# A change to a kernel

A Trainium2 kernel in raw Bass. Each change is traced through the code before it is run; then its result is given, and at the end why.

## The inputs

The reference program's inputs, by name, type and shape:

~~~text
x: float32 [2, 1024, 256]
cond_1024: float32 [2, 256]
mask_BxS_bf1: bool [2, 1024]
L0_cond_norm_g: float32 [256]
L0_cond_norm_b: float32 [256]
L0_cond_Wq: float32 [256, 256]
L0_cond_bq: float32 [256]
L0_cond_Wk: float32 [256, 256]
L0_cond_bk: float32 [256]
L0_cond_Wv: float32 [256, 256]
L0_cond_bv: float32 [256]
L0_cond_emb_W: float32 [256, 512]
L0_cond_emb_b: float32 [512]
L0_cond_sn_g: float32 [256]
L0_cond_sn_b: float32 [256]
L0_cond_out_W: float32 [256, 256]
L0_cond_out_b: float32 [256]
L1_cond_ln_g: float32 [256]
L1_cond_ln_b: float32 [256]
L1_cond_Wg: float32 [256, 256]
L1_cond_bg: float32 [256]
L1_cond_Wb: float32 [256, 256]
L1_cond_bb: float32 [256]
L1_cond_Wqkv: float32 [768, 256]
L1_cond_bqkv: float32 [768]
L1_cond_Wp: float32 [256, 256]
L1_cond_bp: float32 [256]
L1_cond_W1: float32 [1024, 256]
L1_cond_b1: float32 [1024]
L1_cond_W2: float32 [256, 1024]
L1_cond_b2: float32 [256]
L2_cond_norm1_w: float32 [256]
L2_cond_film1_w: float32 [256, 512]
L2_cond_film1_b: float32 [512]
L2_cond_q_w: float32 [256, 256]
L2_cond_q_b: float32 [256]
L2_cond_k_w: float32 [256, 256]
L2_cond_k_b: float32 [256]
L2_cond_v_w: float32 [256, 256]
L2_cond_v_b: float32 [256]
L2_cond_proj_w: float32 [256, 256]
L2_cond_proj_b: float32 [256]
L2_cond_norm2_w: float32 [256]
L2_cond_film2_w: float32 [256, 512]
L2_cond_film2_b: float32 [512]
L2_cond_mlp_w1: float32 [256, 1024]
L2_cond_mlp_b1: float32 [1024]
L2_cond_mlp_w2: float32 [1024, 256]
L2_cond_mlp_b2: float32 [256]
L3_cond_wq: float32 [256, 256]
L3_cond_bq: float32 [256]
L3_cond_wk: float32 [256, 256]
L3_cond_bk: float32 [256]
L3_cond_wv: float32 [256, 256]
L3_cond_bv: float32 [256]
L3_cond_wo: float32 [256, 256]
L3_cond_bo: float32 [256]
L3_cond_ln1_g: float32 [256]
L3_cond_ln1_b: float32 [256]
L3_cond_ada1_w: float32 [256, 512]
L3_cond_ada1_b: float32 [512]
L3_cond_ln2_g: float32 [256]
L3_cond_ln2_b: float32 [256]
L3_cond_ada2_w: float32 [256, 512]
L3_cond_ada2_b: float32 [512]
L3_cond_ff_w1: float32 [256, 1024]
L3_cond_ff_b1: float32 [1024]
L3_cond_ff_w2: float32 [1024, 256]
L3_cond_ff_b2: float32 [256]
~~~

## The kernel

This version passes the check below. Parts that the changes do not touch are left out, as marked.

~~~python
from contextlib import ExitStack
import numpy as np
import concourse.bass as bass
from concourse import mybir
F32 = mybir.dt.float32
BF16 = mybir.dt.bfloat16
U8 = mybir.dt.uint8
ACT = mybir.ActivationFunctionType
ALU = mybir.AluOpType
AX = mybir.AxisListType
P = 128
B = 2
T = 1024
D = 256
H = 16
HD = D // H
NH = B * H
CC = D // P
NT = B * T // P
TT = T // P
CW = 512
NC = B * T // CW
CT = CW // P
CPB = T // CW
FF = 4 * D
FC = FF // P
PARTS = 3
Q_PARTS = (0, 0, 0, 1, 1, 2)
K_PARTS = (0, 1, 2, 0, 1, 0)
ROW_MASK = HD * len(Q_PARTS)
ROW_MAX = ROW_MASK + 1
MAX_ROWS = ROW_MASK + 1
EXP_ROWS = ROW_MASK + 3
LDS = 4
SITES = ("l0_out", "l1", "l3_attn", "l3_mlp", "l2_attn", "l2_mlp")
AB = {n: i for i, n in enumerate(SITES)}
AB["l0_in"] = len(SITES)
NS = len(SITES)
# ... lines 39 to 50 left out
ROWS = ["bq0", "bv0", "ob0", "gate0", "gate1", "bv1", "bp1", "bg1", "bb1", "lng1", "lnb1",
# ... lines 52 to 54 left out
def build(nc, ins, out):
    ctx = ExitStack()
    with ctx:
        def sb(name, shape, dt=F32):
            return ctx.enter_context(nc.sbuf_tensor(name, shape, dt))
# ... lines 60 to 63 left out
        S = Sems()
# ... lines 65 to 67 left out
        HEADED = ("l1", "l3")
        NQK = 2 * CC * NC
        TURNED = tuple(n for n in NORMS if n != "l1_post")
        COUNTS = {
            "xh": (NORMS, NC), "transposed": (TURNED, 2 * NC), "h": (TURNED, 2 * NC),
            "pre": (ADDS, NC), "out": (ADDS, 2 * NC), "x": (ADDS, 2 * NC),
            "hid": (("l2", "l3"), FC * NC), "gelu": (("l2", "l3"), FC * NC),
# ... lines 75 to 82 stand in the diff
        for n in ("out_used", "max_turned", "max_split", "max_copied", "max_min", "max_hi"):
            COUNTS[n] = (HEADED, NH)
# ... lines 85 to 92 left out
        def at(name, stage, value):
            stages, per_stage = COUNTS[name]
            return S[name], value + stages.index(stage) * per_stage
        X = sb("X", [P, NT, D])
        hT = sb("hT", [P, CC, B * T])
        xh = sb("xh", [P, 2, CT, D])
        arena = sb("arena", [P, 4 * NT * D])
        aux = sb("aux", [P, NT * D])
# ... lines 101 to 104 left out
        wM = sb("wM", [P, 8, CC * D])
        cols = sb("cols", [P, NCOL])
        rows = sb("rows", [P, len(ROWS), D])
# ... lines 108 to 114 left out
        ab = sb("ab", [P, NS + 1, 2, CC, B])
        abrow = sb("abrow", [P, B, 2, D])
# ... lines 117 to 129 left out
        Vc = sb("Vc", [P, 2, 2 * HD, TT])
        OE = sb("OE", [P, 2, 256])
# ... lines 132 to 138 stand in the diff
        maskb = arena[:, 3 * Q4 + 2304:3 * Q4 + 2816].bitcast(BF16)
        kTs = arena[:, 0:Q4].rearrange("p (m t) -> p m t", m=CC)
        q_sb = arena[:, Q4:2 * Q4].rearrange("p (n d) -> p n d", d=D)
# ... lines 142 to 150 left out
        QS = arena[:, 0:Q4 // 2].bitcast(BF16).rearrange("p (s t) -> p s t", s=LDS)
        KS = arena[:, Q4 // 2:Q4].bitcast(BF16).rearrange("p (s t) -> p s t", s=LDS)
        PT = arena[:, Q4:2 * Q4].rearrange("p (s t) -> p s t", s=4)
# ... lines 154 to 160 stand in the diff
        PT4 = arena[:, 3 * Q4:].rearrange("p (k q) -> p k q", k=TT)
        P2 = work[:, :, :].rearrange("p (s h) t -> p s (h t)", s=2)
        G = arena[:, 0:2 * FC * CW].rearrange("p (s f t) -> p s f t", s=2, f=FC)
        wM1 = wM[:, 0:4, :].rearrange("p a b -> p (a b)").rearrange("p (k n) -> p k n", k=CC)
        wM2 = wM[:, 4:8, :].rearrange("p a b -> p (a b)").rearrange("p (f d) -> p f d", f=FC)
        PQK = nc.dram_tensor("pqk", (2, NH, HD, PARTS, T), BF16, kind="Internal").ap()
        OD = nc.dram_tensor("od", (NH, 2 * HD, T), F32, kind="Internal").ap()
        RD = nc.dram_tensor("rd", (NH, T), F32, kind="Internal").ap()
        MD = nc.dram_tensor("md", (NH, T), BF16, kind="Internal").ap()
        PS = ctx.enter_context(nc.psum_tensor("PS", [P, 8, CW], F32))
        def bank(i):
            return PS[:, i, :]
# ... lines 173 to 176 left out
        ready = {
            "l0_in": lambda e, c: e.wait_ge(S[f"x_{c}"], 16),
            "l0_out": lambda e, c: e.wait_ge(S["l0_y"], 2 * c + 2),
            "l1": lambda e, c: e.wait_ge(*at("x", "l0", 2 * c + 2)),
            "l1_post": lambda e, c: e.wait_ge(*at("x", "l1a", 2 * c + 2)),
            "l2_attn": lambda e, c: e.wait_ge(S["x_l1"], c + 1),
            "l2_mlp": lambda e, c: e.wait_ge(*at("x", "l2a", 2 * c + 2)),
# ... lines 184 to 188 left out
        def norm_stats(dve, site, src, c):
            ready[site](dve, c)
            for k in range(CT):
                n = CT * c + k
                nc.vector.bn_stats(stats[:, n, :], src[:, n, :]).then_inc(S["stats"], 1)
            done = NT * ORDER.index(site) + CT * (c + 1)
            dve.wait_ge(S["stats"], done)
            for k in range(CT):
                n = CT * c + k
                last = nc.vector.bn_aggr(mv[:, n, :], stats[:, n, :])
            last.then_inc(S["moments"], 1)
            if site in RMS:
                sl = slice(CT * c, CT * c + CT)
                dve.wait_ge(S["moments"], NC * ORDER.index(site) + c + 1)
                nc.vector.tensor_tensor(ve[:, sl], mv[:, sl, 0], mv[:, sl, 0], ALU.mult).then_inc(S["msq"], 1)
                r = 2 * (NC * (site == "l2_mlp") + c)
                dve.wait_ge(S["msq"], r + 1)
                nc.vector.tensor_tensor(mv[:, sl, 1], mv[:, sl, 1], ve[:, sl], ALU.add).then_inc(S["msq"], 1)
        def norm_rstd(pool, site, c):
            k = NC * ORDER.index(site) + c
            sl = slice(CT * c, CT * c + CT)
            if site in RMS:
                pool.wait_ge(S["msq"], 2 * (NC * (site == "l2_mlp") + c) + 2)
# ... lines 212 to 217 left out
        def norm_apply(dve, site, src, c):
            i = NC * ORDER.index(site) + c
            dve.wait_ge(S["rstd"], i + 1)
            if site == "l1_post" and c >= 2:
                dve.wait_ge(S["x_l1"], c - 1)
            elif c >= 2:
                dve.wait_ge(*at("transposed", site, 2 * (c - 1)))
            for k in range(CT):
                n = CT * c + k
                if site in RMS:
                    last = nc.vector.tensor_scalar(xh[:, c % 2, k, :], src[:, n, :], rstd[:, n:n + 1],
                                                   None, ALU.mult)
                else:
# ... lines 231 to 236 stand in the diff
                if c:
                    pe.wait_ge(*at("h", site, 2 * (c - 1) + m + 1))
# ... lines 239 to 242 left out
        def norm_modulate(act, site, c, func=ACT.Identity):
            b = c // CPB
            i = AB[site]
            for m in range(CC):
                act.wait_ge(*at("transposed", site, 2 * c + m + 1))
                nc.scalar.activation(hT[:, m, c * CW:(c + 1) * CW], bank(m), func,
                                     bias=ab[:, i, 1, m, b:b + 1],
                                     scale=ab[:, i, 0, m, b:b + 1]).then_inc(S["h"], 1)
# ... lines 251 to 254 left out
        def add_rows(pool, site, name, row):
            for c in range(NC):
                pool.wait_ge(*at("xh", site, c + 1))
# ... lines 258 to 261 left out
        def add_to_x(dve, name, c, b0):
            dve.wait_ge(*at("pre", name, c + 1))
            for p in range(2):
                n = CT * c + 2 * p
                dve.wait_ge(*at("out", name, 2 * c + p + 1))
                nc.vector.tensor_tensor(X[:, n:n + 2, :], banks2t(b0 + p), X[:, n:n + 2, :],
                                        ALU.add).then_inc(S["x"], 1)
        def project_tiles(pe, name, c, b0, lhs, w, wait_bank=True):
            nk = len(w)
            for p in range(2):
                if c and wait_bank:
                    pe.wait_ge(*at("x", name, 2 * (c - 1) + p + 1))
                for q in range(2):
                    for k in range(nk):
                        last = nc.tensor.matmul(PS[:, b0 + p, q * D:(q + 1) * D], lhs(k, 2 * p + q), w[k],
# ... lines 277 to 297 stand in the diff
            act.dma_start(ident[:, :], ins["ident"]).then_inc(S["small"], 16)
# ... lines 299 to 317 stand in the diff
            nc.vector.memset(mhalf[:, :], -0.5)
            nc.vector.memset(zeros8[:, :], 0.0)
# ... lines 320 to 322 left out
            nc.vector.tensor_copy(condBC, condT[:, :, :, None].to_broadcast([P, CC, B, P])).then_inc(S["cond_bc"], 1)
# ... lines 324 to 326 left out
        def dve_cond2(dve):
            dve.wait_ge(S["mask_u8"], 32)
            for q in (0, 32):
                nc.vector.tensor_scalar(maskf[q:q + 1, :], masku[q:q + 1, :], 1.0, 3e38, ALU.subtract,
                                        ALU.mult).then_inc(S["mask_f32"], 1)
            dve.wait_ge(S["mask_f32"], 2)
            for q in (0, 32):
                last = nc.vector.tensor_scalar(maskb[q:q + 1, :], maskf[q:q + 1, :], 10.0, None, ALU.mult)
            last.then_inc(S["mask_bias"], 1)
            dve.wait_ge(S["cond_cols"], 1)
            nc.vector.tensor_tensor(mods[:, :, :], PS[:, 5, 0:4 * NS * B].rearrange("p (i b) -> p i b", b=B),
                                    cols[:, 0:4 * NS, None].to_broadcast([P, 4 * NS, B]), ALU.add).then_inc(S["mod"], 1)
            dve.wait_ge(S["mod"], 1)
            m4 = mods[:, :, :].rearrange("p (s h c) b -> p s h c b", s=NS, h=2)
            nc.vector.tensor_scalar(modg[:, :], m4[:, :, 0], 1.0, None, ALU.add).then_inc(S["mod"], 1)
            dve.wait_ge(S["mod"], 2)
            nc.vector.tensor_copy(modg[:, 1], m4[:, 1, 0]).then_inc(S["mod"], 1)
            dve.wait_ge(S["mod"], 3)
            g = cols[:, COL_G:COL_G + 2 * NS].rearrange("p (s c) -> p s c", s=NS)
            bb = cols[:, COL_B:COL_B + 2 * NS].rearrange("p (s c) -> p s c", s=NS)
            for b in range(B):
                nc.vector.tensor_tensor(ab[:, 0:NS, 0, :, b], modg[:, :, :, b], g, ALU.mult)
                nc.vector.tensor_tensor(ab[:, 0:4, 1, :, b], modg[:, 0:4, :, b], bb[:, 0:4], ALU.mult).then_inc(S["mod"], 1)
            dve.wait_ge(S["mod"], 5)
            for b in range(B):
                nc.vector.tensor_tensor(ab[:, 0:4, 1, :, b], ab[:, 0:4, 1, :, b], m4[:, 0:4, 1, :, b], ALU.add)
                last = nc.vector.tensor_copy(ab[:, 4:6, 1, :, b], m4[:, 4:6, 1, :, b])
            last.then_inc(S["ab"], 1)
            dve.wait_ge(S["cond_rows"], 1)
            dve.wait_ge(S["rows"], 16)
            for b in range(B):
                r = rows[:, ROW["bg1"]:ROW["bb1"] + 1, :]
                nc.vector.tensor_tensor(abrow[:, b], banks2t(6 + b), r, ALU.add).then_inc(S["abrow"], 1)
                dve.wait_ge(S["abrow"], 3 * b + 1)
                nc.vector.tensor_tensor(xh[:, 1, b, :], abrow[:, b, 0], rows[:, ROW["lnb1"], :], ALU.mult).then_inc(S["abrow"], 1)
                dve.wait_ge(S["abrow"], 3 * b + 2)
                nc.vector.tensor_tensor(abrow[:, b, 0], abrow[:, b, 0], rows[:, ROW["lng1"], :], ALU.mult)
                nc.vector.tensor_tensor(abrow[:, b, 1], abrow[:, b, 1], xh[:, 1, b, :], ALU.add).then_inc(S["abrow"], 1)
            dve.wait_ge(S["w_l0"], 16)
            for b in range(B):
                gate = rows[:, ROW["gate0"] + b, :]
                nc.vector.tensor_tensor(gbias[:, b], rows[:, ROW["ob0"], :], gate, ALU.mult)
                last = nc.vector.tensor_tensor(wo_g[:, b], wA[:, 3], gate[:, None, :].to_broadcast([P, CC, D]), ALU.mult)
            last.then_inc(S["gated"], 1)
        def pe_l0(pe):
            pe.wait_ge(S["consts"], 2)
            for c in range(NC + 1):
                if c < NC:
                    norm_transpose(pe, "l0_in", c)
                if c == 0:
                    continue
# ... lines 378 to 385 stand in the diff
                        pe.wait_ge(S["l0_kT"], 2 * (d - 1) + m + 1)
                    for k in range(CC):
                        last = nc.tensor.matmul(bank(4 + m), wA[:, 1, k, m * P:(m + 1) * P], h_chunk(k, d),
                                                start=(k == 0), stop=(k == CC - 1))
                    last.then_inc(S["l0_kp"], 1)
                for p in range(2):
                    for j, w in ((0, 0), (1, 2)):
                        u = 2 * (2 * d + p) + j
                        if u >= 2:
                            pe.wait_ge(S["l0_qv"], u - 1)
                        for q in range(2):
                            for k in range(CC):
                                last = nc.tensor.matmul(PS[:, 6 + j, q * D:(q + 1) * D],
# ... lines 399 to 404 stand in the diff
                    pe.wait_ge(*at("h", "l0_in", 2 * NC)) if c == 0 else pe.wait_ge(S["l0_qT"], 2 * (c - 1) + m + 1)
                    for k in range(CT):
                        last = nc.tensor.transpose(PS[:, m, k * P:(k + 1) * P],
                                                   q_sb[:, CT * c + k, m * P:(m + 1) * P], ident[:, :])
                    last.then_inc(S["l0_qTp"], 1)
            for g in range(NT // 2):
                pe.wait_ge(S["l0_kexp"], 2 * (g // (TT // 2)) + 2)
# ... lines 412 to 419 left out
            pe.wait_ge(S["l0_kT"], 2 * NC)
            pe.wait_ge(S["l0_ekt"], NT // 2)
            for b in range(B):
                for m in range(CC):
                    for k in range(TT):
                        n = TT * b + k
                        last = nc.tensor.matmul(PS[:, 4, (CC * b + m) * P:(CC * b + m + 1) * P],
                                                ekt[:, n, m * P:(m + 1) * P], v_sb[:, n, m * P:(m + 1) * P],
# ... lines 428 to 433 stand in the diff
                if g >= 2:
                    pe.wait_ge(S["l0_y"], g - 1)
# ... lines 436 to 450 left out
                    project_tiles(pe, "l0", d, 2, lambda k, q: h_tile(k, CT * d + q),
                                  [wo_g[:, d // CPB, k, :] for k in range(CC)])
        def act_l0(act):
# ... lines 454 to 474 left out
            for c in range(NC):
                for m in range(CC):
                    act.wait_ge(S["l0_qTp"], 2 * c + m + 1)
                    nc.scalar.copy(qTs[:, m, c * CW:(c + 1) * CW], bank(m)).then_inc(S["l0_qT"], 1)
# ... lines 479 to 481 left out
            act.wait_ge(S["ab"], 1)
# ... lines 483 to 486 left out
        def dve_l0(dve):
            dve_cond(dve)
            for c in range(NC + 2):
                if c < NC:
# ... lines 491 to 501 stand in the diff
                        dve.wait_ge(S["l0_qvp"], 2 * g + j + 1)
                        nc.vector.tensor_tensor(dst[:, 2 * g:2 * g + 2, :], banks2t(6 + j),
                                                rows[:, ROW[r], None, :].to_broadcast([P, 2, D]),
                                                ALU.add).then_inc(S["l0_qv"], 1)
                    dve.wait_ge(S["l0_qv"], 2 * g + 1)
                    nc.vector.tensor_reduce(q_red[:, 2 * g:2 * g + 2, 0, :], q_heads(g), AX.X,
                                            ALU.max).then_inc(S["l0_qmax"], 1)
            for b in range(B):
                for m in range(CC):
                    i = CC * b + m
                    dve.wait_ge(S["l0_kT"], 2 * (CPB * b + CPB - 1) + m + 1)
                    nc.vector.tensor_reduce(k_nmax[:, i:i + 1], kTs[:, m, b * T:(b + 1) * T], AX.X, ALU.max,
                                            negate=True).then_inc(S["l0_kmax"], 1)
            for g in range(NT // 2):
                sl = q_red[:, 2 * g:2 * g + 2, 1, :]
                dve.wait_ge(S["l0_qexp"], g + 1)
# ... lines 518 to 523 stand in the diff
                nc.vector.tensor_copy(ekt[:, 2 * g:2 * g + 2, :], banks2t(2 + g % 2)).then_inc(S["l0_ekt"], 1)
            dve.wait_ge(S["l0_kexp"], B * CC)
            nc.vector.reciprocal(k_sum[:, :], k_sum[:, :]).then_inc(S["l0_kinv"], 1)
            dve.wait_ge(S["l0_kinv"], 1)
            dve.wait_ge(S["l0_ctxp"], 1)
            for b in range(B):
                for m in range(CC):
                    i = CC * b + m
                    nc.vector.scalar_tensor_tensor(ctx_sb[:, b, m, :], PS[:, 4, i * P:(i + 1) * P],
                                                   k_sum[:, i:i + 1], bdmask[:, :], ALU.mult,
                                                   ALU.mult).then_inc(S["l0_ctx"], 1)
            for c in range(NC + 2):
                if c < NC:
                    norm_stats(dve, "l0_out", q_sb, c)
                if 1 <= c <= NC:
# ... lines 539 to 544 stand in the diff
                norm_rstd(pool, "l0_in", c)
            for g in range(NT // 2):
# ... lines 547 to 550 left out
            for g in range(NT // 2):
                pool.wait_ge(S["l0_qinv"], g + 1)
                nc.gpsimd.tensor_tensor(q_heads(g), q_heads(g),
                                        q_red[:, 2 * g:2 * g + 2, 1, :, None].to_broadcast([P, 2, H, HD]),
                                        ALU.mult).then_inc(S["l0_qn"], 1)
# ... lines 556 to 559 left out
        HEADS = {
# ... lines 561 to 563 left out
        SITE = {"l1": "l1", "l3": "l3_attn"}
        LAYER = {"l1": 0, "l3": 1}
        def pe_qkv(pe, L):
            w, rot = HEADS[L]["w"], HEADS[L]["rope"]
# ... lines 568 to 622 left out
        def dve_split(dve, L, i, stage):
            if stage == 0:
                if HEADS[L]["rope"]:
                    j, c = i % (2 * CC), i // (2 * CC)
                    t0 = (c % CPB) * CW
# ... lines 628 to 640 left out
                    nc.vector.tensor_tensor(work[:, i % 2, :], work[:, i % 2, :], work[:, 2 + i % 2, :],
                                            ALU.add).then_inc(S["rot"], 1)
# ... lines 643 to 652 left out
        def act_qkv(act, L):
# ... lines 654 to 662 left out
            act_split(act, L, NQK - 1, 1)
        def dve_qkv(dve, L):
# ... lines 665 to 674 stand in the diff
                for j in range(2 * CC):
                    i = 2 * CC * d + j
# ... lines 677 to 681 left out
                for p in range(2):
                    dve.wait_ge(*at("vp", L, 2 * d + p + 1))
                    for q in range(2):
                        k = (CT * d + 2 * p + q) % TT
                        last = nc.vector.tensor_tensor(
                            Vh[:, b * H:(b + 1) * H, :, k],
                            PS[:, 2 + p, q * D:(q + 1) * D].rearrange("p (h d) -> p h d", h=H),
# ... lines 689 to 696 stand in the diff
                t0 = (c % CPB) * CW
                sp.wait_ge(*at("part2", L, i + 1))
                sp.dma_start(PQK[qk, h0:h0 + H // 2, :, :, t0:t0 + CW].rearrange("h d s t -> (h d) s t"),
                             parts[:, i % 4, :, :]).then_inc(S[f"pqk_{i % 4}"], 16)
        def v(it, per_head, e, const=0):
            k = per_head * e + const
            return k if it is None else it * (4 * per_head) + k
# ... lines 704 to 716 left out
        def head_at(it, e):
            return e if it is None else it * 4 + e
# ... lines 719 to 735 stand in the diff
                    pe.wait_ge(*at("out_used", L, v(it, 1, e, -1)))
                nc.tensor.transpose(PS[:, 6 + e % 2, 256:320].bitcast(BF16)[0:16, 0:P], msplit[:, e % 4, :],
# ... lines 738 to 748 left out
            def values(it, e, t):
# ... lines 750 to 754 left out
                for j in range(4):
                    last = nc.tensor.matmul(PS[32 * j:32 * j + 32, 6 + e % 2, 0:256], Vc[:, e % 2, :, t],
                                            PT[:, t % 4, 256 * j:256 * j + 256], start=(t == 0), stop=(t == TT - 1))
                last.then_inc(S["values"], 1)
# ... lines 759 to 766 stand in the diff
                        values(it, e - 1, TT - 1)
                    if t == 3 and not last_of(it, e, 1):
                        max_turn(it, e + 1)
# ... lines 770 to 783 stand in the diff
            def turned(it, e):
                act.wait_ge(*at("max_turned", L, v(it, 1, e, 1)))
                nc.scalar.copy(mrow[:, e % 4, :], PS[:, 6 + e % 2, 256:320].bitcast(BF16)[0:16, 0:P]
                               ).then_inc(S["max_copied"], 1)
            def out_copy(it, e):
                act.wait_ge(*at("values", L, v(it, 8, e, 8)))
                if it is not None or e >= 2:
                    act.wait_ge(*at(f"stored_{e % 2}", L, v2(it, e - 2, 16)))
                nc.scalar.copy(OE[:, e % 2, :], PS[:, 6 + e % 2, 0:256]).then_inc(S["out_used"], 1)
            def step(it, e):
                for t in range(TT):
# ... lines 795 to 797 left out
                    nc.scalar.activation(PT[:, t % 4, :], bank2(2 * (t % 2)), ACT.Exp,
                                         scale=HEADS[L]["scale"]).then_inc(S["exp"], 1)
# ... lines 800 to 828 left out
        def sp_heads(sp, L):
            def stack(it, e):
                s = e % LDS
                i = head_at(it, e)
                if it is not None or e >= LDS:
                    sp.wait_ge(*at("scores", L, v(it, 8, e, 8 - 8 * LDS)))
                for qk, dst in ((0, QS), (1, KS)):
                    groups = [(0, 3), (3, 5), (5, 6)]
                    for lo, hi in groups:
                        rows_ = dst[HD * lo:HD * hi, s, :]
                        if qk == 0:
                            src = PQK[qk, bass.ds(i, 1), :, Q_PARTS[lo], :].to_broadcast([hi - lo, HD, T])
                        else:
                            src = PQK[qk, bass.ds(i, 1), :, 0:hi - lo, :].rearrange("i d s t -> i s d t")
                        sp.dma_start(rows_, src).then_inc(S[f"stack_{s}"], 16)
                if L == "l3":
                    sp.dma_start(KS[ROW_MASK:ROW_MASK + 1, s, :], MD[bass.ds(i, 1), :]
                                 ).then_inc(S[f"stack_{s}"], 16)
            def head_v(it, e):
                if it is not None or e >= 2:
                    sp.wait_ge(*at("values", L, v(it, 8, e, -8)))
                sp.dma_start(Vc[:, e % 2, 0:HD, :], Vh[:, bass.ds(head_at(it, e), 1), :, :]
                             ).then_inc(S[f"head_v_{e % 2}"], 16)
            def store(it, e):
                sp.wait_ge(*at("out_used", L, v(it, 1, e, 1)))
                i = head_at(it, e)
                sp.dma_start(OD[bass.ds(i, 1)].rearrange("i r (j t) -> i j r t", j=4), OE[:, e % 2, :]
                             ).then_inc(S[f"stored_{e % 2}"], 16)
            def max_row(it, e):
# ... lines 858 to 864 stand in the diff
                    head_v(it, e + 1)
                if it is not None or e:
# ... lines 867 to 906 stand in the diff
            for m in range(CC):
# ... lines 908 to 924 stand in the diff
                if c == 0:
                    pe.wait_ge(*at("max_used", L, 16 * NH))
                project_tiles(pe, XN[L], c, 4,
                              lambda k, q: OTn[:, c % 2, k, q * P:(q + 1) * P],
# ... lines 929 to 943 stand in the diff
                    norm_rstd(pool, "l1_post", c)
                if c == 0:
# ... lines 946 to 948 left out
                pool.wait_ge(*at("xh", "l1_post", d + 1))
# ... lines 950 to 955 left out
        def pe_l2(pe):
            pe.wait_ge(S["w_l2"], 16)
            for c in range(NC + 1):
# ... lines 959 to 963 left out
                pe.wait_ge(*at("h", "l2_attn", 2 * d + 2))
# ... lines 965 to 1034 left out
        def act_l2(act):
# ... lines 1036 to 1045 left out
            for n in range(NT + 1):
# ... lines 1047 to 1054 left out
                if n and n % CT == 0:
                    c = n // CT - 1
                    for m in range(CC):
# ... lines 1058 to 1060 left out
                        nc.scalar.copy(OTn[:, c % 2, m, :], bank(6)).then_inc(S["l2_oT"], 1)
        def l2_turn_copy(eng, n, half):
            q = n % CT
            eng.wait_ge(S["l2_turned"], 2 * n + half + 1)
            if n >= CT and q == 0:
                eng.wait_ge(S["l2_op"], 2 * (n // CT))
            src = PS[:, 4 + half, :].rearrange("p (k q) -> p k q", k=4)
            dst = PT4[:, 4 * half:4 * half + 4, q * P:(q + 1) * P]
            if half:
                nc.scalar.copy(dst, src).then_inc(S["l2_turn_used"], 1)
            else:
# ... lines 1072 to 1081 stand in the diff
                        dve.wait_ge(S["l2_vp"], g + 1)
                        nc.vector.tensor_tensor(V2[:, 2 * g:2 * g + 2, :], banks2t(2 + p),
                                                rows[:, ROW["bv2"], None, :].to_broadcast([P, 2, D]),
                                                ALU.add).then_inc(S["l2_v"], 1)
            def maximum(n):
# ... lines 1087 to 1090 left out
                nc.vector.tensor_scalar(nm2[:, n:n + 1], nm2[:, n:n + 1], D ** -0.5, None,
                                        ALU.mult).then_inc(S["l2_max"], 1)
            maximum(0)
            for n in range(NT):
# ... lines 1095 to 1097 left out
                nc.vector.reciprocal(rinv2[:, n:n + 1], sum2[:, n:n + 1]).then_inc(S["l2_rinv"], 1)
                l2_turn_copy(dve, n, 0)
                if n % CT == CT - 1:
# ... lines 1101 to 1103 left out
                    for p in range(2):
                        dve.wait_ge(*at("out", "l2a", 2 * c + p + 1))
                        for q in range(2):
                            k = CT * c + 2 * p + q
# ... lines 1108 to 1113 stand in the diff
                if c < NC:
                    norm_transpose(pe, site, c)
                if 1 <= c <= NC:
                    d = c - 1
                    pe.wait_ge(*at("h", site, 2 * d + 2))
                    if d == 0:
                        pe.wait_ge(*at("x", {"l2": "l2a", "l3": "l3a"}[L], 2 * NC))
                        if L == "l3":
                            pe.wait_ge(*at("out_used", "l3", NH))
# ... lines 1123 to 1135 left out
        def act_mlp(act, L, site, col):
            for c in range(NC + 1):
                if c < NC:
                    norm_modulate(act, site, c)
                if c:
# ... lines 1141 to 1143 left out
                    for f in range(FC):
                        act.wait_ge(*at("hid", L, FC * d + f + 1))
                        nc.scalar.activation(G[:, d % 2, f, :], bank(4 + (FC * d + f) % 4), ACT.Gelu,
# ... lines 1147 to 1163 stand in the diff
            sp.wait_ge(*at("x", "l1a", 2 * NC))
            sp.dma_start(wB[:, 0:6], ins["w_l3"].rearrange("w (k p) n -> p w k n", p=P)).then_inc(S["w_l3"], 16)
            sp.wait_ge(*at("x", "l2a", 2 * NC))
            sp.dma_start(rope, ins["rope"].rearrange("a p t -> p a t")).then_inc(S["rope"], 16)
# ... lines 1168 to 1174 stand in the diff
                sp.dma_start(out.rearrange("b (n p) d -> p (b n) d", p=P)[:, CT * c:CT * c + CT, :],
                             X[:, CT * c:CT * c + CT, :]).then_inc(S["stored"], 16)
            sp.wait_ge(S["stored"], 16 * NC)
        @block.scalar
        def _(act):
# ... lines 1180 to 1189 left out
            act_mlp(act, "l3", "l3_mlp", COL_M3)
        @block.vector
        def _(dve):
# ... lines 1193 to 1205 stand in the diff
            def row(name):
                return lambda b: rows[:, ROW[name], :]
            def rstds(site):
# ... lines 1209 to 1221 left out
            pool_heads(pool, "l3")
            rstds("l3_mlp")
# ... lines 1224 to 1230 stand in the diff
            pe_heads_out(pe, "l1")
            pe_l2(pe)
# ... lines 1233 to 1237 left out
def kernel(**inputs):
# ... lines 1239 to 1260 left out
    rows = np.stack([l(0, "bq"), l(0, "bv"), l(0, "out_b"), a["cond_1024"][0], a["cond_1024"][1],
                     bqkv[2], l(1, "bp"), l(1, "bg"), l(1, "bb"), l(1, "ln_g"), l(1, "ln_b"),
                     l(2, "v_b"), l(2, "proj_b"), l(2, "mlp_b2"), l(3, "bv"), l(3, "bo"), l(3, "ff_b2")])
    cond_w = np.concatenate([l(0, "emb_W"), l(1, "Wg").T, l(1, "Wb").T, halves(l(3, "ada1_w")),
                             halves(l(3, "ada2_w")), l(2, "film1_w"), l(2, "film2_w")], axis=1)
    rot = HD // 2
# ... lines 1267 to 1291 left out
    ins = {k[3:]: nc.dram_tensor(k, x.shape, mybir.dt.from_np(x.dtype), kind="ExternalInput").ap()
# ... lines 1293 to 1297 left out
~~~

## The check

Each version is built for the chip and then run in the instruction-level simulator with its race detector on. The run must end, and the outputs must be finite and agree with the reference within bounds. A version can fail by a data race, a semaphore race, a deadlock, NaN or inf, wrong values, a read of memory that it has not written, or a refusal by the build. The simulator fills memory that was never written with NaN and refuses most reads of bytes that still belong to an earlier tile.

## Change 1, to the kernel above

~~~diff
--- before.py
+++ after.py
@@ -75,8 +75,8 @@
             "v": (HEADED, 2 * NC), "vp": (HEADED, 2 * NC),
             "max_used": (HEADED, 2 * TT * NH), "max_scores": (HEADED, 2 * TT * NH),
             "exp": (HEADED, TT * NH), "scores": (HEADED, TT * NH), "values": (HEADED, TT * NH),
-            "sums": (HEADED, 16), "sums_inv": (HEADED, 1), "sums_back": (HEADED, 16),
-            "sums_raw": (HEADED, 1), "on": (HEADED, NC), "ones": (HEADED, 1), "rot": (("l3",), NQK),
+            "sums": (HEADED, 16 * B), "sums_inv": (HEADED, B), "sums_back": (HEADED, 16 * B),
+            "sums_raw": (HEADED, B), "on": (HEADED, NC), "ones": (HEADED, 1), "rot": (("l3",), NQK),
         }
         for n in ("qkp", "qk_used", "r1", "part0", "part1", "part2"):
             COUNTS[n] = (HEADED, NQK)
@@ -132,7 +132,8 @@
         k_nmax = sb("k_nmax", [P, CC * B])
         k_sum = sb("k_sum", [P, CC * B])
         Q4 = NT * D
-        condW = arena[:, 0:CC * NS * 2 * D].rearrange("p (k n) -> p k n", k=CC)
+        condW = (wM[:, :, :].rearrange("p a b -> p (a b)").rearrange("p (k n) -> p k n", k=CC),
+                 aux[:, 0:CC * 4 * D].rearrange("p (k n) -> p k n", k=CC))
         condBC = arena[:, 3 * Q4:3 * Q4 + CC * B * P].rearrange("p (k b m) -> p k b m", k=CC, b=B)
         maskf = arena[:, 3 * Q4 + 1024:3 * Q4 + 2048]
         masku = arena[:, 3 * Q4 + 2048:3 * Q4 + 2304].bitcast(U8)
@@ -154,7 +155,7 @@
         Vh = arena[:, 2 * Q4:3 * Q4].rearrange("p (i d k) -> p i d k", i=NH, d=HD)
         OTn = aux[:, 0:2 * CC * CW].rearrange("p (s m t) -> p s m t", s=2, m=CC)
         RT = aux[:, 2 * CC * CW:].rearrange("p (s m t) -> p s m t", s=2, m=CC)
-        Rs = arena[:, 3 * Q4:3 * Q4 + 256]
+        Rs = arena[:, 3 * Q4:3 * Q4 + B * P].rearrange("p (b t) -> p b t", b=B)
         QT2 = arena[:, 0:Q4].rearrange("p (m t) -> p m t", m=CC)
         KT2 = arena[:, Q4:2 * Q4].rearrange("p (m t) -> p m t", m=CC)
         V2 = arena[:, 2 * Q4:3 * Q4].rearrange("p (n d) -> p n d", d=D)
@@ -231,6 +232,13 @@
                     last = nc.vector.tensor_scalar(xh[:, c % 2, k, :], src[:, n, :], mv[:, n, 0:1],
                                                    rstd[:, n:n + 1], ALU.subtract, ALU.mult)
             last.then_inc(S["xh"], 1)
+        def norm_ahead(dve, site, src, c, lag=1):
+            norm_stats(dve, site, src, c)
+            if 0 <= c - lag < 2:
+                norm_apply(dve, site, src, c - lag)
+        def norm_rest(dve, site, src, c):
+            if 2 <= c < NC:
+                norm_apply(dve, site, src, c)
         def norm_transpose(pe, site, c):
             pe.wait_ge(*at("xh", site, c + 1))
             for m in range(CC):
@@ -277,21 +285,25 @@
                                                 start=(k == 0), stop=(k == nk - 1))
                 last.then_inc(S["out"], 1)
         def sp_loads(sp):
-            sp.dma_start(condW, ins["cond_w"].rearrange("(k p) n -> p k n", p=P)).then_inc(S["w_cond"], 16)
             for c in range(NC):
                 sp.dma_start(X[:, CT * c:CT * c + CT, :],
                              ins["x"].rearrange("b (n p) d -> p (b n) d", p=P)[:, CT * c:CT * c + CT, :]
                              ).then_inc(S[f"x_{c}"], 16)
             sp.dma_start(wA[:, 0:4], ins["w_l0"].rearrange("w (k p) n -> p w k n", p=P)).then_inc(S["w_l0"], 16)
+            for part, w in enumerate(condW):
+                sp.dma_start(w, ins["cond_w"].rearrange("(k p) n -> p k n", p=P)[:, :, part * 8 * D:part * 8 * D + w.shape[2]]
+                             ).then_inc(S["w_cond"], 16)
             sp.dma_start(masku[0:1], ins["mask"][0:1, :]).then_inc(S["mask_u8"], 16)
             sp.dma_start(masku[32:33], ins["mask"][1:2, :]).then_inc(S["mask_u8"], 16)
             sp.dma_start(wB[:, 0:4], ins["w_l1"].rearrange("w (k p) n -> p w k n", p=P)).then_inc(S["w_l1"], 16)
-            sp.dma_start(wM1, ins["w_m2a"].rearrange("(k p) n -> p k n", p=P)).then_inc(S["w_m2"], 16)
-            sp.dma_start(wM2, ins["w_m2b"].rearrange("(k p) n -> p k n", p=P)).then_inc(S["w_m2"], 16)
             sp.wait_ge(S["mask_bias"], 1)
             for b in range(B):
                 sp.dma_start(MD[b * H:(b + 1) * H, :],
                              maskb[32 * b:32 * b + 1, None, :].to_broadcast([1, H, T])).then_inc(S["mask_dram"], 16)
+        def sp_loads_later(sp):
+            sp.wait_ge(S["cond_cols"], 1)
+            sp.dma_start(wM1, ins["w_m2a"].rearrange("(k p) n -> p k n", p=P)).then_inc(S["w_m2"], 16)
+            sp.dma_start(wM2, ins["w_m2b"].rearrange("(k p) n -> p k n", p=P)).then_inc(S["w_m2"], 16)
         def act_loads(act):
             act.dma_start(cols[:, :], ins["cols"]).then_inc(S["small"], 16)
             act.dma_start(condT[:, :, :], ins["condT"]).then_inc(S["small"], 16)
@@ -299,19 +311,22 @@
             act.dma_start(bdmask[:, :], ins["bdmask"]).then_inc(S["small"], 16)
             act.dma_start(rows[:, :, :], ins["rows"].partition_broadcast(P)).then_inc(S["rows"], 16)
         def pe_cond(pe):
-            pe.wait_ge(S["w_cond"], 16)
+            pe.wait_ge(S["w_cond"], 32)
+            pe.wait_ge(S["l0_kT"], 2 * NC)
+            pe.wait_ge(S["l0_qv"], 4 * NC)
             pe.wait_ge(S["small"], 64)
             pe.wait_ge(S["scond"], 1)
             pe.wait_ge(S["cond_bc"], 1)
             for b in range(B):
                 for k in range(CC):
                     last = nc.tensor.matmul(bank(6 + b), condBC[:, k, b, :],
-                                            condW[:, k, 2 * D:4 * D], start=(k == 0), stop=(k == CC - 1))
+                                            condW[0][:, k, 2 * D:4 * D], start=(k == 0), stop=(k == CC - 1))
             last.then_inc(S["cond_rows"], 1)
             for i in range(4 * NS):
                 c = scond if i < 4 else condT
+                w, j = (condW[0], i) if i < 16 else (condW[1], i - 16)
                 for k in range(CC):
-                    last = nc.tensor.matmul(PS[:, 5, i * B:(i + 1) * B], condW[:, k, i * P:(i + 1) * P],
+                    last = nc.tensor.matmul(PS[:, 5, i * B:(i + 1) * B], w[:, k, j * P:(j + 1) * P],
                                             c[:, k, :], start=(k == 0), stop=(k == CC - 1))
             last.then_inc(S["cond_cols"], 1)
         def dve_cond(dve):
@@ -378,8 +393,6 @@
                 d = c - 1
                 if d == 0:
                     pe.wait_ge(S["w_l0"], 16)
-                    pe.wait_ge(S["ab"], 1)
-                    pe.wait_ge(S["abrow"], 6)
                 pe.wait_ge(*at("h", "l0_in", 2 * d + 2))
                 for m in range(CC):
                     if d:
@@ -399,6 +412,7 @@
                                                         h_tile(k, CT * d + 2 * p + q), wA[:, w, k, :],
                                                         start=(k == 0), stop=(k == CC - 1))
                         last.then_inc(S["l0_qvp"], 1)
+            pe_cond(pe)
             for c in range(NC):
                 pe.wait_ge(S["l0_qn"], 2 * c + 2)
                 for m in range(CC):
@@ -428,6 +442,7 @@
                                                 start=(k == 0), stop=(k == TT - 1))
             last.then_inc(S["l0_ctxp"], 1)
             pe.wait_ge(S["l0_ctx"], 4)
+            pe.wait_ge(S["abrow"], 6)
             pe.wait_ge(S["l0_qT"], 2 * NC)
             pe.wait_ge(S["l0_qv"], 4 * NC)
             for g in range(NT // 2):
@@ -491,11 +506,11 @@
                     norm_stats(dve, "l0_in", X, c)
                 if 1 <= c <= NC:
                     norm_apply(dve, "l0_in", X, c - 1)
-                if c == 1:
-                    dve_cond2(dve)
                 if c < 2:
                     continue
                 d = c - 2
+                if d == 0:
+                    dve.wait_ge(S["rows"], 16)
                 for p in range(2):
                     g = 2 * d + p
                     for j, (dst, r) in enumerate(((q_sb, "bq0"), (v_sb, "bv0"))):
@@ -518,6 +533,7 @@
                 nc.vector.tensor_reduce(sl, q_heads(g), AX.X, ALU.add).then_inc(S["l0_qsum"], 1)
                 dve.wait_ge(S["l0_qsum"], g + 1)
                 nc.vector.reciprocal(sl, sl).then_inc(S["l0_qinv"], 1)
+            dve_cond2(dve)
             dve.wait_ge(S["mask_dram"], 32)
             for g in range(NT // 2):
                 dve.wait_ge(S["l0_ektp"], g + 1)
@@ -539,6 +555,7 @@
                     norm_apply(dve, "l0_out", q_sb, c - 1)
                 if c >= 2:
                     add_to_x(dve, "l0", c - 2, 2)
+                    norm_ahead(dve, "l1", X, c - 2)
         def pool_l0(pool):
             pool.wait_ge(S["consts"], 1)
             for c in range(NC):
@@ -665,10 +682,7 @@
             two_ones = float(np.array([0x3F803F80], np.uint32).view(np.float32)[0])
             nc.vector.memset(arena[ROW_MASK:EXP_ROWS, 0:Q4], two_ones).then_inc(S["ones"], 1)
             for c in range(NC + 2):
-                if c < NC:
-                    norm_stats(dve, SITE[L], X, c)
-                if 1 <= c <= NC:
-                    norm_apply(dve, SITE[L], X, c - 1)
+                norm_rest(dve, SITE[L], X, c - 1)
                 if c < 2:
                     continue
                 d = c - 2
@@ -689,8 +703,8 @@
                             rows[:, ROW[HEADS[L]["bv"]], :].rearrange("p (h d) -> p h d", h=H), ALU.add)
                     last.then_inc(S["v"], 1)
             dve_split(dve, L, NQK - 1, 2)
-        def sp_qkv(sp, L):
-            for i in range(NQK):
+        def sp_parts(sp, L, pieces):
+            for i in pieces:
                 j, c = i % (2 * CC), i // (2 * CC)
                 qk, m = j // 2, j % 2
                 h0 = (c // CPB) * H + m * (H // 2)
@@ -719,17 +733,16 @@
         def last_of(it, e, ahead):
             return it is None and e + ahead >= NH
         def pe_heads(pe, L):
-            def max_tile(it, e, t):
+            def max_tile(it, e, t, half):
                 s = e % LDS
-                if t == 0:
+                if t == 0 and half == 0:
                     pe.wait_ge(*at(f"stack_{s}", L, v4(it, e, 16 * HEADS[L]["loads"])))
-                for half in range(2):
-                    r = 2 * t + half
-                    if it is not None or 16 * e + r >= 2:
-                        pe.wait_ge(*at("max_used", L, v(it, 16, e, r - 1)))
-                    nc.tensor.matmul(bank(4 + half), QS[0:MAX_ROWS, s, t * P:(t + 1) * P],
-                                     KS[0:MAX_ROWS, s, half * CW:(half + 1) * CW],
-                                     start=True, stop=True).then_inc(S["max_scores"], 1)
+                r = 2 * t + half
+                if it is not None or 16 * e + r >= 2:
+                    pe.wait_ge(*at("max_used", L, v(it, 16, e, r - 1)))
+                nc.tensor.matmul(bank(4 + half), QS[0:MAX_ROWS, s, t * P:(t + 1) * P],
+                                 KS[0:MAX_ROWS, s, half * CW:(half + 1) * CW],
+                                 start=True, stop=True).then_inc(S["max_scores"], 1)
             def max_turn(it, e):
                 pe.wait_ge(*at("max_split", L, v(it, 1, e, 1)))
                 if it is not None or e >= 2:
@@ -759,8 +772,10 @@
             def step(it, e):
                 for t in range(TT):
                     if not last_of(it, e, 2):
-                        max_tile(it, e + 2, t)
+                        max_tile(it, e + 2, t, 0)
                     scores(it, e, t)
+                    if not last_of(it, e, 2):
+                        max_tile(it, e + 2, t, 1)
                     if t:
                         values(it, e, t - 1)
                     elif it is not None or e:
@@ -770,14 +785,15 @@
             if L == "l1":
                 pe.wait_ge(S["consts"], 2)
             pe.wait_ge(*at("ones", L, 1))
-            pe.wait_ge(*at("h", SITE[L], 2 * NC))
             pe.wait_ge(*at("qk_used", L, NQK))
-            pe.wait_ge(*at("v", L, 2 * NC))
             for e in range(2):
                 for t in range(TT):
-                    max_tile(None, e, t)
+                    for half in range(2):
+                        max_tile(None, e, t, half)
                 if e == 0:
                     max_turn(None, 0)
+            pe.wait_ge(*at("h", SITE[L], 2 * NC))
+            pe.wait_ge(*at("v", L, 2 * NC))
             heads_loop(pe, step)
             values(None, NH - 1, TT - 1)
         def act_heads(act, L):
@@ -858,7 +874,30 @@
                 sp.wait_ge(*at("max_copied", L, v(it, 1, e, 1)))
                 sp.dma_start(QS[ROW_MAX:ROW_MAX + 2, e % LDS, :].rearrange("p (t c) -> p t c", t=TT),
                              mrow[:, e % 4, :]).then_inc(S[f"max_row_{e % LDS}"], 16)
+            def sums(b):
+                sp.dma_start(Rs[:, b, :], OD[b * H:(b + 1) * H, HD, :].rearrange("i (j t) -> i j t", j=TT)
+                             ).then_inc(S["sums"], 16)
+            def sums_back(b):
+                sp.wait_ge(*at("sums_inv", L, b + 1))
+                sp.dma_start(RD[b * H:(b + 1) * H, :].rearrange("i (j t) -> i j t", j=TT), Rs[:, b, :]
+                             ).then_inc(S["sums_back"], 16)
+                sp.wait_ge(*at("sums_back", L, 16 * (b + 1)))
+                for c in range(b * CPB, (b + 1) * CPB):
+                    t0 = (c % CPB) * CW
+                    for m in range(CC):
+                        h0 = b * H + m * (H // 2)
+                        sp.dma_start(RT[:, c % 2, m, :],
+                                     RD[h0:h0 + H // 2, None, t0:t0 + CW].to_broadcast([H // 2, HD, CW])
+                                     ).then_inc(S[f"heads_out_{c % 2}"], 16)
             def step(it, e):
+                if it is None and e == NH - 3:
+                    for s in range(2):
+                        sp.wait_ge(*at(f"stored_{s}", L, 16 * (H // 2)))
+                    sums(0)
+                    for c in range(CPB):
+                        load_out(sp, L, c)
+                if it is None and e == NH - 1:
+                    sums_back(0)
                 if not last_of(it, e, 3):
                     stack(it, e + 3)
                 if not last_of(it, e, 1):
@@ -867,40 +906,35 @@
                     store(it, e - 1)
                 if not last_of(it, e, 1):
                     max_row(it, e + 1)
+            sp_parts(sp, L, range(NQK // B))
             sp.wait_ge(*at("ones", L, 1))
             if L == "l1":
                 for s in range(LDS):
-                    sp.dma_start(KS[ROW_MASK:ROW_MASK + 1, s, :].bitcast(F32), ins["zeros"]).then_inc(S["zero_rows"], 16)
+                    sp.dma_start(KS[ROW_MASK:ROW_MASK + 1, s, :].bitcast(F32), ins["zeros"]
+                                 ).then_inc(S["zero_rows"], 16)
                 sp.wait_ge(S["zero_rows"], 16 * LDS)
             else:
                 sp.wait_ge(S["mask_dram"], 32)
-            sp.wait_ge(*at("v", L, 2 * NC))
+            for s in range(4):
+                sp.wait_ge(*at(f"pqk_{s}", L, 16 * (NQK // B // 4)))
+            for e in range(3):
+                stack(None, e)
+            sp.wait_ge(*at("v", L, NC))
+            head_v(None, 0)
+            sp_parts(sp, L, range(NQK // B, NQK))
             for s in range(4):
                 sp.wait_ge(*at(f"pqk_{s}", L, 16 * (NQK // 4)))
-            for e in range(3):
-                stack(None, e)
-            head_v(None, 0)
+            sp.wait_ge(*at("v", L, 2 * NC))
             max_row(None, 0)
             heads_loop(sp, step)
             store(None, NH - 1)
             for s in range(2):
                 sp.wait_ge(*at(f"stored_{s}", L, 16 * (NH // 2)))
-            sp.dma_start(Rs, OD[:, HD, :].rearrange("i (j t) -> i j t", j=4)).then_inc(S["sums"], 16)
-            for c in range(2):
+            sums(1)
+            for c in range(CPB, NC):
+                sp.wait_ge(*at("out", XN[L], 2 * (c - 1)))
                 load_out(sp, L, c)
-            sp.wait_ge(*at("sums_inv", L, 1))
-            sp.dma_start(RD.rearrange("i (j t) -> (i j) t", j=4), Rs).then_inc(S["sums_back"], 16)
-            sp.wait_ge(*at("sums_back", L, 16))
-            for c in range(NC):
-                if c >= 2:
-                    sp.wait_ge(*at("out", XN[L], 2 * (c - 1)))
-                    load_out(sp, L, c)
-                b, t0 = c // CPB, (c % CPB) * CW
-                for m in range(CC):
-                    h0 = b * H + m * (H // 2)
-                    sp.dma_start(RT[:, c % 2, m, :],
-                                 RD[h0:h0 + H // 2, None, t0:t0 + CW].to_broadcast([H // 2, HD, CW])
-                                 ).then_inc(S[f"heads_out_{c % 2}"], 16)
+            sums_back(1)
         XN = {"l1": "l1a", "l3": "l3a"}
         def load_out(sp, L, c):
             b, t0 = c // CPB, (c % CPB) * CW
@@ -908,17 +942,29 @@
                 h0 = b * H + m * (H // 2)
                 sp.dma_start(OTn[:, c % 2, m, :], OD[h0:h0 + H // 2, 0:HD, t0:t0 + CW]
                              ).then_inc(S[f"heads_out_{c % 2}"], 16)
-        def dve_heads_out(dve, L):
-            dve.wait_ge(*at("sums", L, 16))
-            nc.vector.reciprocal(Rs, Rs).then_inc(S["sums_raw"], 1)
-            dve.wait_ge(*at("sums_raw", L, 1))
-            nc.vector.tensor_scalar(Rs, Rs, HEADS[L]["rsum"], None, ALU.mult).then_inc(S["sums_inv"], 1)
-            for c in range(NC):
+        def dve_heads_out(dve, L, after):
+            def invert(b):
+                r = Rs[:, b, :]
+                dve.wait_ge(*at("sums", L, 16 * (b + 1)))
+                nc.vector.reciprocal(r, r).then_inc(S["sums_raw"], 1)
+                dve.wait_ge(*at("sums_raw", L, b + 1))
+                nc.vector.tensor_scalar(r, r, HEADS[L]["rsum"], None, ALU.mult).then_inc(S["sums_inv"], 1)
+            def divide(c):
                 dve.wait_ge(*at(f"heads_out_{c % 2}", L, 64 * (c // 2 + 1)))
                 nc.vector.tensor_tensor(OTn[:, c % 2], OTn[:, c % 2], RT[:, c % 2], ALU.mult).then_inc(S["on"], 1)
-                if c:
-                    add_to_x(dve, XN[L], c - 1, 4)
-            add_to_x(dve, XN[L], NC - 1, 4)
+            invert(0)
+            for c in range(CPB):
+                divide(c)
+            for c in range(CPB):
+                add_to_x(dve, XN[L], c, 4)
+            invert(1)
+            for c in range(CPB):
+                norm_ahead(dve, after, X, c)
+            for c in range(CPB, NC):
+                divide(c)
+            for c in range(CPB, NC):
+                add_to_x(dve, XN[L], c, 4)
+                norm_ahead(dve, after, X, c)
         def pe_heads_out(pe, L):
             for c in range(NC):
                 pe.wait_ge(*at("on", L, c + 1))
@@ -929,15 +975,13 @@
                               [HEADS[L]["w"][:, 3, k, :] for k in range(CC)])
         def dve_l1_post(dve):
             for c in range(NC + 2):
-                if c < NC:
-                    norm_stats(dve, "l1_post", X, c)
-                if 1 <= c <= NC:
-                    norm_apply(dve, "l1_post", X, c - 1)
+                norm_rest(dve, "l1_post", X, c - 1)
                 if c >= 2:
                     d = c - 2
                     sl = X[:, CT * d:CT * d + CT, :]
                     dve.wait_ge(S["l1_mod"], 2 * d + 2)
                     nc.vector.tensor_tensor(sl, sl, xh[:, d % 2], ALU.add).then_inc(S["x_l1"], 1)
+                    norm_ahead(dve, "l2_attn", X, d, lag=2)
         def pool_l1_post(pool):
             for c in range(NC + 1):
                 if c < NC:
@@ -1072,10 +1116,7 @@
                 nc.vector.tensor_copy(dst, src).then_inc(S["l2_turn_used"], 1)
         def dve_l2(dve):
             for c in range(NC + 2):
-                if c < NC:
-                    norm_stats(dve, "l2_attn", X, c)
-                if 1 <= c <= NC:
-                    norm_apply(dve, "l2_attn", X, c - 1)
+                norm_rest(dve, "l2_attn", X, c - 1)
                 if c >= 2:
                     for p in range(2):
                         g = 2 * (c - 2) + p
@@ -1108,6 +1149,7 @@
                             last = nc.vector.scalar_tensor_tensor(X[:, k, :], PS[:, 7, q * D:(q + 1) * D],
                                                                   rinv2[:, k:k + 1], X[:, k, :], ALU.mult, ALU.add)
                         last.then_inc(S["x"], 1)
+                    norm_ahead(dve, "l2_mlp", X, c)
         def pe_mlp(pe, L, site):
             pe.wait_ge(S["w_m" + L[1]], 32)
             for c in range(NC + 2):
@@ -1147,17 +1189,16 @@
                                              bias=cols[:, col + f:col + f + 1]).then_inc(S["gelu"], 1)
         def dve_mlp(dve, L, site):
             for c in range(NC + 3):
-                if c < NC:
-                    norm_stats(dve, site, X, c)
-                if 1 <= c <= NC:
-                    norm_apply(dve, site, X, c - 1)
+                norm_rest(dve, site, X, c - 1)
                 if c >= 3:
                     add_to_x(dve, MLP[L], c - 3, 2)
+                    if L == "l2":
+                        norm_ahead(dve, "l3_attn", X, c - 3)
         block = ctx.enter_context(nc.Block())
         @block.sync
         def _(sp):
             sp_loads(sp)
-            sp_qkv(sp, "l1")
+            sp_loads_later(sp)
             sp_heads(sp, "l1")
             sp.wait_ge(*at("x", "l0", 2 * NC))
             sp.dma_start(wA[:, 0:4], ins["w_l2"].rearrange("w (k p) n -> p w k n", p=P)).then_inc(S["w_l2"], 16)
@@ -1168,7 +1209,6 @@
             sp.wait_ge(*at("x", "l2m", 2 * NC))
             sp.dma_start(wM1, ins["w_m3a"].rearrange("(k p) n -> p k n", p=P)).then_inc(S["w_m3"], 16)
             sp.dma_start(wM2, ins["w_m3b"].rearrange("(k p) n -> p k n", p=P)).then_inc(S["w_m3"], 16)
-            sp_qkv(sp, "l3")
             sp_heads(sp, "l3")
             for c in range(NC):
                 sp.wait_ge(*at("x", "l3m", 2 * c + 2))
@@ -1193,13 +1233,13 @@
             dve_l0(dve)
             dve_qkv(dve, "l1")
             dve_heads(dve, "l1")
-            dve_heads_out(dve, "l1")
+            dve_heads_out(dve, "l1", "l1_post")
             dve_l1_post(dve)
             dve_l2(dve)
             dve_mlp(dve, "l2", "l2_mlp")
             dve_qkv(dve, "l3")
             dve_heads(dve, "l3")
-            dve_heads_out(dve, "l3")
+            dve_heads_out(dve, "l3", "l3_mlp")
             dve_mlp(dve, "l3", "l3_mlp")
         @block.gpsimd
         def _(pool):
@@ -1224,7 +1264,6 @@
             add_rows(pool, "l3_mlp", "l3m", row("b23"))
         @block.tensor
         def _(pe):
-            pe_cond(pe)
             pe_l0(pe)
             pe_qkv(pe, "l1")
             pe_heads(pe, "l1")
~~~

### Trace

Step 1. Hunks in order.
- COUNTS: `sums`, `sums_inv`, `sums_back`, `sums_raw` scale by B.
- `condW` moves from arena to `wM` plus `aux`; `Rs` becomes [P, B, 128].
- New `norm_ahead` (stats plus the first two applies) and `norm_rest` (applies 2 and 3).
- Loads: `w_cond` in two DMAs; the `wM1`, `wM2` loads move behind `cond_cols`.
- `pe_cond` waits `w_cond` 32, `l0_kT`, `l0_qv`, and runs inside `pe_l0`; the waits on `ab` and `abrow` go, and an `abrow` wait returns before the y matmuls.
- `dve_cond2` moves behind the q sums, with an earlier `rows` wait.
- The `l0_out` loop gains `norm_ahead(dve, "l1", X, c - 2)`; `dve_qkv` keeps only `norm_rest`.
- `sp_qkv` becomes `sp_parts`, split per batch inside `sp_heads`; `max_tile` goes per half.
- Softmax sums, `load_out`, `RT` and division go per batch; `norm_ahead` is added in `dve_heads_out`, `dve_l1_post`, `dve_l2`, `dve_mlp`.

Step 2. Constants: D=256, NT=16, TT=8, NC=4, CT=4, CPB=2, NH=32, NS=6. `condW[0]`: 8·512 = 4096 floats over k=2 gives 2048 columns. `condW[1]`: 2·1024 floats gives 1024. The source slices are 0:2048 and 2048:3072, together the former 3072. In `pe_cond`, i=15 ends at 2048 and i=16 becomes j=0 of the second part; i=23 ends at 1024. The row operand `2 * D:4 * D` is columns 512:1024, inside part 0. The indices agree.

Step 3. Is `wM` overwritten while still read? `sp_loads_later` waits `cond_cols` 1, put on the last matmul of `pe_cond`; the Trainium skill's TensorE page says that matmuls complete in program order, so every reader is finished. For `aux`, what else of l0 lies there is in left-out lines.

Step 4. PSUM for the moved `pe_cond`: banks 6 and 7 were evacuated by DVE under `l0_qv`, and `pe.wait_ge(S["l0_qv"], 4 * NC)` is 16, the full count (2 per g, 8 g). Bank 5 was evacuated under `l0_kT`, waited at 8. The later y matmuls follow `pe.wait_ge(S["abrow"], 6)`, and `dve_cond2` increments `abrow` 3 per b, which is 6. DVE reads bank 5 before that. Ordered.

Step 5. Can `dve_cond2` in its new place block? It waits `cond_cols`, which needs `l0_qv` 16, all issued earlier by DVE, and `l0_kT` 8 from ACT. `mask_bias` releases SP, and then `mask_dram` releases DVE. Its scratch `xh[:, 1, b, :]` was last read by PE transposes that precede the `l0_qvp` already awaited. No cycle in the printed lines.

Step 6. Now the `l0_out` loop on DVE, `for c in range(NC + 2)`:
- `if c < NC: norm_stats(dve, "l0_out", q_sb, c)`
- `if 1 <= c <= NC:` `norm_apply(dve, "l0_out", q_sb, c - 1)`
- `if c >= 2:` `add_to_x(dve, "l0", c - 2, 2)` and then `norm_ahead(dve, "l1", X, c - 2)`.

`norm_ahead` begins with `norm_stats`. Four `bn_stats` increment `S["stats"]` by 1 each, followed by
`done = NT * ORDER.index(site) + CT * (c + 1)` and `dve.wait_ge(S["stats"], done)`.
This is an absolute count which assumes that all stats of earlier sites have been issued. Does that hold with the two sites interleaved?

Step 7. `ORDER` is left out, but the passing code fixes the positions. There DVE issues all `l0_in` stats, then `l0_out`, then `l1`, and each wait must be reachable from what DVE itself issued. The first `l0_in` wait is 16·idx+4 with 4 issued, so idx is 0. The first `l0_out` wait has 20 issued, so idx is at most 1, and being distinct from 0 it is 1. The first `l1` wait has 36 issued, so idx is at most 2, and hence 2.

Step 8. The new counts by hand. After the `l0_in` loop, `stats` = 16.
- c=0: `l0_out` tile 0 brings 20; the wait is 16+4=20, met.
- c=1: 24; the wait is 24, met.
- c=2: 28; the wait is 28, met. `norm_apply` of chunk 1 and `add_to_x` of chunk 0 follow. Then `norm_ahead("l1", X, 0)`: `ready["l1"]` asks `x` at 2, which `add_to_x` chunk 0 gives. Four `bn_stats` bring `stats` to 32. The wait is 16·2 + 4·1 = 36.

32 is below 36. The missing four increments are those of `l0_out` chunk 3, issued by the same DVE stream at c=3, behind this wait.

Step 9. Could another engine supply them? In the printed lines only `norm_stats` increments `S["stats"]`, and only DVE calls it. The page on queues calls the VectorE queue strict FIFO, so the c=3 instructions cannot pass the wait. The wait is never met. DVE stops; `l0_out` chunk 3 never gets its moments, PE waits for `xh` of chunk 2, and the other engines starve behind them.

Step 10. The same count would be off for `moments`: the `l1` chunk 0 increment would be the 8th and would stand for `l0_out` chunk 3. That lies behind the stop.

Step 11. Remaining `norm_ahead` places. In `dve_heads_out`, `l1_post` chunks 0 to 3 come with all `l1` stats already issued, so the order stays contiguous. `dve_l1_post` issues all of `l2_attn` after all of `l1_post`; `dve_l2` issues `l2_mlp` after `l2_attn`; `dve_mlp` issues `l3_attn` after `l2_mlp`. Only l0 interleaves two sites, since its own stats still run in the same loop. With `lag=2`, `l2_attn` applies 0 and 1 fall at d=2 and 3, and `norm_rest` gives 2 and 3. Complete.

Step 12. Sums: `sums(b)` moves 16·8·128 elements into `Rs[:, b, :]`, 128·128, equal. For l1 the waits are 16 and 32; `sums(1)` follows `sums_back(0)`, which awaited the inversion, so no two share the semaphore in flight. `RT` for c=0,1 takes 2 DMAs plus 2 from `load_out`: 64 per chunk, as `divide` waits. `pqk` in the first half: 8 pieces over 4 slots is 2 each, waited as 32. These agree. What shares arena beyond `3 * Q4` with `Rs` during heads is left out.

Step 13. Weighing. Shapes, banks and weight moves close on printed lines. The l0 loop holds a DVE self-wait: `stats` reaches 32 while 36 is awaited, on every schedule, with nothing else able to raise it. Earlier l0 instructions show no race. The forecast is a hang in layer 0, at the first `norm_ahead` for "l1".

Verdict before the run: it deadlocks (chance of passing: 4 in 100).

### Result

The version deadlocked.

~~~text
DeadlockException: Deadlock detected!
simulate(): machine quiescent with 41 timeline(s) still parked — deadlock:
  core 0 I-2336: parked on SemWait { wait: SyncWait { sync_type: semaphore, id: 185, ant_name: Some("stats"), wait_mode: sem_ge_imm, wait_value: Some(36), wait_reg: None }, receive_overhead_ns: 7 }
  core 0 I-3990: parked on SemWait { wait: SyncWait { sync_type: semaphore, id: 186, ant_name: Some("moments"), wait_mode: sem_ge_imm, wait_value: Some(8), wait_reg: None }, receive_overhead_ns: 35 }
[cut]
~~~

## Trying a fix

Step 8 found it: the parked `stats` wait for 36 is "l1" chunk 0 at c=2, with 32 counted. The `moments` wait for 8 fits step 10's missing `l0_out` chunk 3. The repair must place each "l1" count after its `l0_out` counterpart, `xh` included. The message is cut.

~~~diff
--- before.py
+++ after.py
@@ -556,5 +556,7 @@
                 if c >= 2:
                     add_to_x(dve, "l0", c - 2, 2)
-                    norm_ahead(dve, "l1", X, c - 2)
+                if c >= 3:
+                    norm_ahead(dve, "l1", X, c - 3)
+            norm_ahead(dve, "l1", X, NC - 1)
         def pool_l0(pool):
             pool.wait_ge(S["consts"], 1)
~~~

At c=3 `l0_out` has issued all 16 stats, so "l1" chunk 0 reaches 36. Its apply falls at c=4, after that of `l0_out` chunk 3, so `xh` stays in order too; `add_to_x` has by then awaited the transposes of the reused slot. Chunk 3 follows the loop. The remaining risk is a hidden fault in the moved `condW`, `Rs` or per-batch loads, whose neighbours are partly left out. A pass is more likely than not. Chance of passing: 77 in 100.

The patched version passed the check.

The pass confirms the recount: c=3 completes the 16 `l0_out` increments before "l1" adds its own, and `xh` keeps its order at c=4. The try's sentence on the counterpart is too weak: every "l1" count must follow the last `l0_out` count, while the failed version already issued the stats of each "l1" chunk after those of the same `l0_out` chunk. The patch cures the fault and gives up one iteration of head start for "l1". The forecast's remark on transposes rests partly on left-out PE lines. The moved `condW`, `Rs` and loads passed only together with the rest, so no hunk is proven alone; the patched version was not run on a chip.

## Why change 1 failed

An absolute target on a shared semaphore is reachable only if enough increments can come without that wait having passed; those that the waiting engine itself must supply have to be issued ahead of the wait. Here the target is `done` in `norm_stats`, and only DVE supplies the increments in the printed lines. Before the change each site's loop on DVE ended before the next site's began, which protected these waits. A chip would hang as well (not run): the PSUM page of the Trainium skill calls VectorE's queue strict FIFO.

The trace in hindsight. The forecast was right and by the real cause. Steps 8 and 9 decided it and hold. Step 7 rested on the left-out `ORDER`, inferring index 2 for "l1" from what the passing loops could reach; the parked target settles it. Step 9 assumed that no left-out line raises `stats`; the deadlock shows that none raised it to 36. The doubts about left-out users of `aux` (step 3) and of the arena beyond `3 * Q4` (step 12) are not touched by the deadlock; the patched version keeps those placements, and the check found no fault in them.

To carry over. When a stage that counts on one shared semaphore with absolute targets is moved into an earlier stage's loop, recount at each wait of both stages which increments can have come by then. See whether missing ones lie behind that wait, in the same in-order engine or through another, and whether the other stage's increments fill a count too early.
